# A change to a kernel

A Trainium2 kernel in raw Bass. Each change is traced through the code before it is run; then its result is given, and at the end why.

## The inputs

From the reference program:

~~~python
kernel_name = 'mk_xattn_ffn_d2_seqx_r8_8385d3'
~~~

The reference program's inputs, by name, type and shape:

~~~text
x: float32 [32, 128, 128]
ctx_1024: float32 [32, 128, 128]
L0_xattn_Wq1: float32 [16, 128, 8]
L0_xattn_bq1: float32 [16, 8]
L0_xattn_Wk1: float32 [16, 128, 8]
L0_xattn_bk1: float32 [16, 8]
L0_xattn_Wv1: float32 [16, 128, 8]
L0_xattn_bv1: float32 [16, 8]
L0_xattn_Wo1: float32 [128, 128]
L0_xattn_bo1: float32 [128]
L0_xattn_ln1_g: float32 [128]
L0_xattn_ln1_b: float32 [128]
L0_xattn_Wq2: float32 [16, 128, 8]
L0_xattn_bq2: float32 [16, 8]
L0_xattn_Wk2: float32 [16, 128, 8]
L0_xattn_bk2: float32 [16, 8]
L0_xattn_Wv2: float32 [16, 128, 8]
L0_xattn_bv2: float32 [16, 8]
L0_xattn_Wo2: float32 [128, 128]
L0_xattn_bo2: float32 [128]
L0_xattn_ln2_g: float32 [128]
L0_xattn_ln2_b: float32 [128]
L0_xattn_W_ff1: float32 [128, 256]
L0_xattn_b_ff1: float32 [256]
L0_xattn_W_ff2: float32 [256, 128]
L0_xattn_b_ff2: float32 [128]
L0_xattn_ln3_g: float32 [128]
L0_xattn_ln3_b: float32 [128]
L0_ffn_router_w: float32 [4, 128, 4]
L0_ffn_router_b: float32 [4, 4]
L0_ffn_ln_g: float32 [4, 4, 128]
L0_ffn_ln_b: float32 [4, 4, 128]
L0_ffn_w1: float32 [4, 4, 128, 512]
L0_ffn_b1: float32 [4, 4, 512]
L0_ffn_w2: float32 [4, 4, 512, 128]
L0_ffn_b2: float32 [4, 4, 128]
L1_xattn_Wk: float32 [128, 128]
L1_xattn_bk: float32 [128]
L1_xattn_Wq: float32 [128, 128]
L1_xattn_bq: float32 [128]
L1_xattn_Wv: float32 [128, 128]
L1_xattn_bv: float32 [128]
L1_xattn_Wo: float32 [128, 128]
L1_xattn_bo: float32 [128]
L1_ffn_gate_W: float32 [128, 8]
L1_ffn_W1: float32 [8, 128, 64]
L1_ffn_b1: float32 [8, 64]
L1_ffn_W2: float32 [8, 64, 128]
L1_ffn_b2: float32 [8, 128]
L1_ffn_Ws1: float32 [128, 64]
L1_ffn_bs1: float32 [64]
L1_ffn_Ws2: float32 [64, 128]
L1_ffn_bs2: float32 [128]
L1_ffn_route_scale: float32 []
~~~

## The kernel

This version passes the check below. Parts that the changes do not touch are left out, as marked.

~~~python
from contextlib import ExitStack
import numpy as np
import concourse.bass as bass
from concourse import mybir
F32 = mybir.dt.float32
F32R = mybir.dt.float32r
BF16 = mybir.dt.bfloat16
ALU = mybir.AluOpType
ACT = mybir.ActivationFunctionType
AX_X = mybir.AxisListType.X
P = 128
GB = 4
GT = GB * P
# ... lines 14 to 18 left out
C_ID, C_MQ, C_MK, C_ONE, C_HEAD = 0, P, 2 * P, 3 * P, 4 * P
# ... lines 20 to 22 left out
def Names(**things):
    return type("Names", (), things)
def some(value):
    return not isinstance(value, int) or value > 0
def held(eng, value):
    return value if isinstance(value, int) else eng.snap(value)
def group(t, g):
    return t[:, bass.ds(g * GB, GB), :]
def seq(t, g, b):
    return t[:, bass.ds(g * GB + b, 1), :]
def over_groups(eng, groups, body):
    body(0, 0, True, False)
    body(1, 1, False, False)
    with eng.Fori(0, (groups - 4) // 2) as i:
        body(2 * i + 2, 0, False, False)
        body(2 * i + 3, 1, False, False)
    body(groups - 2, 0, False, False)
    body(groups - 1, 1, False, True)
def ln_sems(sem, name):
    return Names(stats=sem(name + "_stats"), aggr=sem(name + "_aggr"), var=sem(name + "_var"),
                           root=sem(name + "_root"), norm=sem(name + "_norm"))
ROOT_STEPS = 11
MAGIC = float(0x5F3759DF)
def inverse_root(dve, s, n, t):
# ... lines 47 to 62 left out
def ln_stats(dve, s, src, t):
    for b in range(GB):
        ins = dve.bn_stats(t.st[:, b, :], src(b))
    ins.then_inc(s.stats, 1)
def ln_aggregate(dve, s, n, t):
# ... lines 68 to 80 left out
def ln_apply(dve, s, n, src, dst, t):
    dve.wait_ge(s.root, ROOT_STEPS * (n + 1))
    for b in range(GB):
        ins = dve.tensor_scalar(dst(b), src(b), t.mean[:, b:b + 1], t.rs[:, b:b + 1],
                                ALU.subtract, ALU.mult)
    ins.then_inc(s.norm, 1)
def ln_vector(dve, s, n, src, dst, t, wait_dst=None):
    ln_stats(dve, s, src, t)
    ln_aggregate(dve, s, n, t)
    inverse_root(dve, s, n, t)
    if wait_dst:
        wait_dst()
    ln_apply(dve, s, n, src, dst, t)
def diagonal(t, n, step, width):
    return bass.AP(tensor=t.tensor, offset=t.offset, ap=[list(t.ap[0]), [step, n], [1, width]])
def ln_tiles(sb, name):
    t = Names(st=sb(name + "_st", [P, GB, 6], F32), h=sb(name + "_h", [P, GB], mybir.dt.int32))
    t.sum, t.dif, t.dev, t.sq, t.mean, t.ve, t.v, t.y0, t.y1, t.y2, t.rs, t.a, t.b = (
# ... lines 99 to 105 stand in the diff
    U0 = G0 * UNITS
    S0 = G0 * GB
    C0 = (ph - 1) * NG
    LI0 = 0 if ph == 0 else NG
    SCALE = float(HD) ** -0.5
    R = HU * (HD + 1)
    with ExitStack() as ctx:
        def sb(name, shape, dt):
            return ctx.enter_context(nc.sbuf_tensor(f"{name}_{ph}", shape, dt))
# ... lines 115 to 134 left out
        OT = sb("OT", [P, GT], F32)
        Z = sb("Z", [P, GB, P], F32)
        Z2 = sb("Z2", [P, GB, P], F32)
# ... lines 138 to 143 stand in the diff
                eng.wait_ge(s.li.norm, LI0 + g + 1)
            else:
                eng.wait_ge(s.xs_ready, g + 1)
        def after_next(g):
            return not isinstance(g, int) or g + 2 < NG
# ... lines 149 to 152 left out
        block = ctx.enter_context(nc.Block())
        if cross:
            @block.sync
            def _(sp):
                def load(g, par, first, last):
                    if some(C0 + g - 1):
                        sp.wait_ge(s.c_transposed, C0 + g - 1)
                    sp.dma_start(CS[:, par, :, :], ctx_dram[bass.ds(g * GB, GB), :, :].rearrange(
                        "b s d -> s b d")).then_inc(s.c_loaded[par], 16)
                over_groups(sp, NG, load)
        @block.tensor
        def _(pe):
            def transpose_ctx(g, par):
                pe.wait_ge(s.c_loaded[par], 8 * (C0 + g - par) + 16)
                if some(G0 + g):
                    pe.wait_ge(s.v_ready, G0 + g)
                for b in range(GB):
                    ins = pe.transpose(MA[:, b * P:(b + 1) * P], CS[:, par, b, :], K.ident)
# ... lines 171 to 177 stand in the diff
                for b in range(GB):
                    ins = pe.transpose(MA[:, b * P:(b + 1) * P], XS[:, par, b, :], K.ident)
# ... lines 180 to 186 stand in the diff
                pe.wait_ge(s.q_ready, G0 + g + 1)
                pe.matmul(MA, W[:, 1, :], CT[:, par, :], start=True, stop=True).then_inc(s.k_done, 1)
# ... lines 189 to 208 left out
            def scores(g, par, u):
# ... lines 210 to 228 left out
            def weigh(g, par, u):
                b, half = u // 2, u % 2
                pe.wait_ge(s.exp_done, U0 + UNITS * g + u + 1)
                if half == 0:
                    pe.wait_ge(s.ve_ready, S0 + GB * g + b + 1)
                    if some(S0 + GB * g + b):
                        pe.wait_ge(s.on_ready, S0 + GB * g + b)
# ... lines 236 to 239 left out
            def turn_output(g, b):
                pe.wait_ge(s.os_ready, S0 + GB * g + b + 1)
                for half in range(2):
                    ins = pe.transpose(OB[:, 2 * P + half * R:2 * P + (half + 1) * R], OS[:, b % 2, half, :],
                                       K.ident[0:R, 0:R])
# ... lines 245 to 251 stand in the diff
                ins.then_inc(s.o_transposed, 1)
            def project_out(g):
                pe.wait_ge(s.ot_ready, G0 + g + 1)
                for b in range(GB):
# ... lines 256 to 261 stand in the diff
            project_q(0, 0, False)
            project_k(0, 0)
            project_v(0, 0)
            rounded_scores(0, 0, 0)
            def body(g, par, first, last):
                for u in range(UNITS):
# ... lines 268 to 280 left out
                        project_v(g + 1, 1 - par)
                    if u % 2 and (u >= 3 or not first):
# ... lines 283 to 291 stand in the diff
                        weigh(g - 1, 1 - par, UNITS - 1)
# ... lines 293 to 301 stand in the diff
                act.wait_ge(s.c_transposed, C0 + g + 1)
                if some(G0 + g - 1):
                    act.wait_ge(s.v_done, G0 + g - 1)
                act.activation(CT[:, par, :], MA, ACT.Copy).then_inc(s.ct_ready, 1)
            def xt_copy(g, par):
# ... lines 307 to 309 left out
                act.activation(XT[:, par, :], MA, ACT.Copy).then_inc(s.xt_ready, 1)
# ... lines 311 to 342 left out
            def os_copy(g, b):
# ... lines 344 to 347 left out
                act.activation(OS[:, b % 2, :, :], OB[0:R, 0:2 * P].rearrange("p (a q) -> p a q", a=2),
                               ACT.Copy).then_inc(s.os_ready, 1)
            def ot_copy(g):
                act.wait_ge(s.o_transposed, G0 + g + 1)
                if some(G0 + g):
                    act.wait_ge(s.z_done, G0 + g)
                act.activation(OT[:, :], MA, ACT.Copy).then_inc(s.ot_ready, 1)
            def exps(g, u):
                U = U0 + UNITS * g + u
                act.wait_ge(s.st_done, U + 1)
                if some(U - 1):
                    act.wait_ge(s.pv_done, U - 1)
# ... lines 360 to 365 stand in the diff
            xt_copy(0, 0)
            q_bias(0, 0)
# ... lines 368 to 370 left out
            def body(g, par, first, last):
                for u in range(UNITS):
# ... lines 373 to 376 left out
                    if u == 2 and not first:
                        ot_copy(g - 1)
                    if u == 4 and not last:
# ... lines 380 to 386 stand in the diff
                        os_copy(g - 1, GB - 1)
                    if u in (2, 4, 6):
                        os_copy(g, u // 2 - 1)
                    if u == 6 and not last:
                        q_heads(g + 1, 1 - par)
# ... lines 392 to 397 stand in the diff
                return lambda b: seq(X, g, b)
            def apply_input(g, par):
                if some(G0 + g - 1):
                    dve.wait_ge(s.x_transposed, G0 + g - 1)
                if ph == 0:
                    if some(g - 1):
                        dve.wait_ge(s.y_copied, g - 1)
                ln_apply(dve, s.li, LI0 + g, input_source(g), lambda b: XS[:, par, b:b + 1, :], tin)
            def values(g, par):
                dve.wait_ge(s.v_done, G0 + g + 1)
                if some(S0 + GB * (g - 1)):
                    dve.wait_ge(s.ve_ready, S0 + GB * (g - 1))
                dve.tensor_tensor(V[:, par, :, :], MA.rearrange("p (b d) -> p b d", b=GB),
                                  bv.unsqueeze(1).to_broadcast([P, GB, P]), ALU.add).then_inc(s.v_ready, 1)
# ... lines 412 to 418 left out
            def normalise(g, par, b):
# ... lines 420 to 424 left out
                if b == 0:
                    if some(G0 + g - 1):
                        dve.wait_ge(s.o_transposed, G0 + g - 1)
                dve.tensor_tensor(On[:, par, b, :].rearrange("p (h d) -> p h d", h=NH), o[:, :, 0:HD],
                                  rden[:, b % 2, :].unsqueeze(2).to_broadcast([P, NH, HD]),
                                  ALU.mult).then_inc(s.on_ready, 1)
            def read_output(g):
                dve.wait_ge(s.z_done, G0 + g + 1)
                if not norm_out:
                    if some(g):
# ... lines 435 to 447 stand in the diff
                ln_apply(dve, s.lo, G0 + g, lambda b: Z2[:, b, :], lambda b: Z3[:, b, :], tout)
            dve.memset(Kb[:, :, :, :].rearrange("p a r t -> p (a r t)"), 0.0).then_inc(s.zeroed, 1)
            if norm_in:
                for g in range(2):
                    ln_stats(dve, s.li, input_source(g), tin)
# ... lines 453 to 457 left out
            def body(g, par, first, last):
                for u in range(UNITS):
# ... lines 460 to 466 left out
                    if norm_in and after_next(g):
                        if u == 0:
                            ln_stats(dve, s.li, input_source(g + 2), tin)
                            ln_aggregate(dve, s.li, LI0 + g + 2, tin)
                        if u == 1:
                            inverse_root(dve, s.li, LI0 + g + 2, tin)
# ... lines 473 to 495 stand in the diff
                if ph == 1:
                    if some(G0 + g - 1):
                        pool.wait_ge(s.x_transposed, G0 + g - 1)
                    pool.tensor_copy(XS[:, par, :, :], group(Y, g)).then_inc(s.xs_ready, 1)
                if ph == 0:
                    pool.wait_ge(s.li.norm, LI0 + g + 1)
                    pool.tensor_copy(group(Y, g), XS[:, par, :, :]).then_inc(s.y_copied, 1)
            def spread(g, par, b):
                n = S0 + GB * g + b
                pool.wait_ge(s.v_ready, G0 + g + 1)
# ... lines 506 to 508 left out
                for half in range(2):
                    out = diagonal(ve[:, half, :], HU, R + HD + 1, HD)
# ... lines 511 to 523 stand in the diff
                    pool.tensor_tensor(group(Y, g), Z4[:, :, :], shift.unsqueeze(1).to_broadcast([P, GB, P]),
                                       ALU.add).then_inc(s.y_written, 1)
                else:
                    when = held(pool, G0 + g + 1)
                    pool.wait_ge(s.passed, 1)
                    pool.wait_ge(s.z_read, when)
                    pool.tensor_tensor(group(X, g), Z[:, :, :], group(X, g), ALU.add).then_inc(s.z_added, 1)
            pool.memset(Qb[:, :, :, :].rearrange("p a r t -> p (a r t)"), 0.0).then_inc(s.zeroed, 1)
            pool.memset(VE[:, :, :, :, :].rearrange("p a b h c -> p (a b h c)"), 0.0).then_inc(s.zeroed, 1)
            pool.wait_ge(s.zeroed, 3 * (ph + 1))
# ... lines 534 to 540 left out
            def body(g, par, first, last):
                spread(g, par, 1)
# ... lines 543 to 549 stand in the diff
                spread(g, par, 3)
# ... lines 551 to 664 stand in the diff
    le = L[:, :, :].unsqueeze(3).to_broadcast([P, GB, E, E])
    dve.tensor_tensor(T.gt[:, :, :, :], lj, le, ALU.is_gt).then_inc(s.select, 1)
    dve.tensor_tensor(T.ge[:, :, :, :], lj, le, ALU.is_ge).then_inc(s.select, 1)
    dve.wait_ge(s.select, k + 2)
    dve.tensor_tensor(T.ge2[:, :, :, :], T.ge[:, :, :, :],
                      tri.rearrange("p (o e j) -> p o e j", o=1, e=E).to_broadcast([P, GB, E, E]),
                      ALU.mult).then_inc(s.select, 1)
    dve.wait_ge(s.select, k + 3)
    dve.tensor_tensor(T.beat[:, :, :, :], T.gt[:, :, :, :], T.ge2[:, :, :, :], ALU.max).then_inc(s.select, 1)
    dve.wait_ge(s.select, k + 4)
    dve.tensor_reduce(T.rank[:, :, :], T.beat[:, :, :, :], AX_X, ALU.add).then_inc(s.select, 1)
    dve.wait_ge(s.select, k + 5)
    dve.tensor_scalar(T.sel[:, :, :], T.rank[:, :, :], 1.5, None, ALU.is_lt).then_inc(s.select, 1)
    dve.wait_ge(s.select, k + 6)
def select_tiles(sb, E):
    t = Names()
    t.gt, t.ge, t.ge2, t.beat = (sb(f"sel_{x}", [P, GB, E, E], F32) for x in ("gt", "ge", "ge2", "beat"))
    t.rank, t.sel = sb("sel_rank", [P, GB, E], F32), sb("sel_sel", [P, GB, E], F32)
    return t
def experts(nc, ps, s, NG, X, Y, D, K):
    NL, E, FC = D.NL, D.E, D.FC
    F = FC * P
    with ExitStack() as ctx:
        def sb(name, shape, dt):
            return ctx.enter_context(nc.sbuf_tensor("moe_" + name, shape, dt))
# ... lines 690 to 701 left out
        muS, muSb = sb("muS", [P, GB, E], F32), sb("muSb", [P, GB, E], F32)
# ... lines 703 to 709 stand in the diff
            for l in range(NL):
                over_groups(eng, NG, lambda g, par, first, last: body(l, g, par, last))
# ... lines 712 to 728 left out
        def _(pe):
# ... lines 730 to 747 left out
            def up(l, g, par, e):
# ... lines 749 to 761 left out
            def down(l, g, e):
                k = E * (NG * l + g) + e
                if some(k - 1):
                    pe.wait_ge(s.combined, k - 1)
                pe.wait_ge(s.gelu_done, FC * (k + 1))
                for b in range(GB):
                    for c in range(FC):
                        ins = pe.matmul(YB[:, e % 2, b * P:(b + 1) * P], HT[:, e % 2, c, b * P:(b + 1) * P],
                                        D.w2[:, l, e, c, :], start=c == 0, stop=c == FC - 1)
                ins.then_inc(s.y_done, 1)
# ... lines 772 to 781 left out
            def body(l, g, par, last):
                nxt = following(l, g, last)
                for e in range(E):
                    if e + 1 < E:
                        up(l, g, par, e + 1)
                    elif nxt:
                        up(*nxt, 1 - par, 0)
                    down(l, g, e)
                    if e == 0 and nxt:
                        transposes(*nxt, 1 - par)
                    if e == 1 and nxt:
                        router(*nxt, 1 - par)
            layers(pe, body)
        @block.scalar
        def _(act):
# ... lines 797 to 822 left out
            def body(l, g, par, last):
                nxt = following(l, g, last)
                for e in range(E):
                    if e + 1 < E:
                        gelu(l, g, e + 1)
                    elif nxt:
                        gelu(*nxt, 0)
                    if e == 0 and nxt:
                        high(*nxt, 1 - par)
                    if e == 2 and nxt:
                        tanh(*nxt)
            layers(act, body)
        @block.vector
# ... lines 836 to 848 stand in the diff
                if some(FC * E * (n - 1)):
# ... lines 850 to 852 left out
            def gates(l, g, par):
# ... lines 854 to 858 left out
                dve.tensor_tensor(Ls[:, :, :], RB[:, 0:GB * E].rearrange("p (b e) -> p b e", b=GB),
                                  sd[:, :].unsqueeze(2).to_broadcast([P, GB, E]), ALU.mult).then_inc(s.r_read, 1)
                dve.wait_ge(s.r_read, n + 1)
                dve.wait_ge(s.mu_ready, n + 1)
                dve.tensor_tensor(L[:, :, :], Ls[:, :, :], muSb[:, :, :], ALU.add).then_inc(s.logits, 1)
# ... lines 864 to 872 left out
            def gates_end(l, g, par):
# ... lines 874 to 883 left out
                dve.tensor_reduce(SG[:, par, :], G[:, par, :, :], AX_X, ALU.add).then_inc(s.gsum_ready, 1)
            def combine(l, g, par, e):
# ... lines 886 to 893 left out
                for b in range(GB):
                    ins = dve.scalar_tensor_tensor(
                        out=seq(Y, g, b) if e == E - 1 else ACC[:, par, b:b + 1, :],
# ... lines 897 to 908 stand in the diff
                nxt = following(l, g, last)
                for e in range(E):
                    if e == 0 and nxt:
                        norm(*nxt, 1 - par)
# ... lines 913 to 915 left out
                    if e == 1 and nxt:
# ... lines 917 to 922 stand in the diff
            def norm(l, g):
                n = NG * l + g
                pool.wait_ge(s.ln.root, ROOT_STEPS * (n + 1))
                if some(n):
                    pool.wait_ge(s.r_read, n)
                pool.tensor_tensor(sd[:, :], tl.v[:, :], tl.rs[:, :], ALU.mult).then_inc(s.sd_ready, 1)
# ... lines 929 to 940 left out
            def begin(l, g, par):
                n = NG * l + g
                pool.wait_ge(s.gsum_ready, n + 1)
                when = held(pool, E * (n - 1))
# ... lines 945 to 959 left out
            def add_to_stream(g):
                when = held(pool, E * ((NL - 1) * NG + g + 1))
# ... lines 962 to 980 left out
def last_experts(nc, ps, s, NG, X, D, K, out):
    E, H = D.E, D.H
    C = E * H // P
    HW = (C + 1) * P
    with ExitStack() as ctx:
        def sb(name, shape, dt):
            return ctx.enter_context(nc.sbuf_tensor("last_" + name, shape, dt))
# ... lines 988 to 996 left out
        sm, rsm = sb("sm", [P, GB], F32), sb("rsm", [P, GB], F32)
        XB = sb("XB", [P, 2, GB, P], F32)
        O = sb("O", [P, 2, GB, P], F32)
        tl, T = ln_tiles(sb, "t"), select_tiles(sb, E)
# ... lines 1001 to 1003 left out
        block = ctx.enter_context(nc.Block())
        @block.sync
        def _(sp):
            def body(g, par, first, last):
                sp.wait_ge(s.o_ready, g + 1)
                sp.dma_start(out[bass.ds(g * GB, GB), :, :].rearrange("b s d -> s b d"), O[:, par, :, :])\
                  .then_inc(s.stored[par], 16)
            over_groups(sp, NG, body)
            sp.wait_ge(s.stored[0], 16 * (NG // 2))
            sp.wait_ge(s.stored[1], 16 * (NG // 2))
        @block.tensor
        def _(pe):
# ... lines 1016 to 1031 left out
            def up(g, par):
# ... lines 1033 to 1056 left out
            def down(g, par):
# ... lines 1058 to 1074 left out
            def body(g, par, first, last):
                spread_gates(g, par)
                if not last:
                    up(g + 1, 1 - par)
                down(g, par)
                if after_next(g):
                    start(g + 2, par)
                if not last:
                    transpose_gates(g + 1)
                if after_next(g):
                    router(g + 2, par)
            over_groups(pe, NG, body)
        @block.scalar
        def _(act):
# ... lines 1089 to 1126 left out
            def body(g, par, first, last):
                if not last:
                    gelu(g + 1, 1 - par)
                if after_next(g):
                    high(g + 2, par)
                if not last:
                    gates(g + 1, 1 - par)
                if after_next(g):
                    expo(g + 2)
            over_groups(act, NG, body)
        @block.vector
        def _(dve):
            def norm(g, par):
                def free():
                    if some(g - 1):
                        dve.wait_ge(s.x_transposed, g - 1)
# ... lines 1143 to 1205 left out
            def body(g, par, first, last):
                apply(g, par)
                if after_next(g):
                    norm(g + 2, par)
                if not last:
                    gates(g + 1)
                result(g, par)
                if after_next(g):
                    low(g + 2, par)
                if not last:
                    split_gates(g + 1, 1 - par)
            over_groups(dve, NG, body)
        @block.gpsimd
        def _(pool):
            def body(g, par, first, last):
                when = held(pool, g - 1)
                pool.wait_ge(s.passed, 1)
                if some(when):
                    pool.wait_ge(s.o_ready, when)
                pool.tensor_tensor(XB[:, par, :, :], group(X, g), D.bs2.unsqueeze(1).to_broadcast([P, GB, P]),
                                   ALU.add).then_inc(s.xb_ready, 1)
# ... lines 1227 to 1234 stand in the diff
LAST_SEMS = ("w_high w_split x_transposed xh_ready xl_ready r_done ex_ready ex_read sig_ready score_ready select "
             "ss_ready sm_ready rsm_ready gate_ready g_transposed gt_ready gl_ready g_spread gated h_done gelu_done "
             "y_done xb_ready o_ready")
ROWS = ["bv0", "bo0", "bv1", "bo1", "bv2", "bo2", "g1", "s1", "g2", "s2", "g3", "s3", "b_ff2", "bs2"]
COLS = [("bq", 3), ("bk", 3), ("b_ff1", 2), ("scale", 1)]
def build(nc, A, dims):
    NB, NL, E0, FC0, E1, H1 = dims
    NG = NB // GB
    with ExitStack() as ctx:
        def sb(name, shape, dt=F32):
            return ctx.enter_context(nc.sbuf_tensor(name, shape, dt))
        def sem(name):
            return ctx.enter_context(nc.semaphore(name))
        def sems(prefix, names):
            return Names(**{n: sem(prefix + n) for n in names.split()})
        X, Y = sb("X", [P, NB, P]), sb("Y", [P, NB, P])
# ... lines 1251 to 1255 left out
        wf1, wf2 = sb("wf1", [P, 2 * P]), sb("wf2", [P, 2, P])
        mrw, mrb = sb("mrw", [P, NL, E0]), sb("mrb", [P, NL * E0])
        mcol = sb("mcol", [P, (2 + FC0) * NL * E0])
        lw1, lw2, lws2 = sb("lw1", [P, E1 * H1 + P]), sb("lw2", [P, E1 * H1 // P, P]), sb("lws2", [P, P])
        lgw, lb1, lb2 = sb("lgw", [P, E1]), sb("lb1", [P, E1 * H1 // P + 1]), sb("lb2", [P, P])
# ... lines 1261 to 1276 stand in the diff
        for n, k in COLS:
            col[n] = cols[:, at:at + k]
            at += k
        NE = NL * E0
        K = Names(
            ident=const[:, C_ID:C_ID + P], ones=const[:, C_ONE:C_ONE + P], head=const[:, C_HEAD:C_HEAD + 4],
# ... lines 1283 to 1287 left out
        with nc.Block() as block:
            @block.sync
            def _(sp):
                loads = [(const, A.const), (X, A.x.rearrange("b s d -> s b d")), (wa, A.wa), (rows, A.rows),
                         (cols, A.cols), (wf1, A.wf1), (wf2, A.wf2)]
                for dst, src in loads:
                    sp.dma_start(dst[:], src).then_inc(early, 16)
                for dst, src in small:
                    sp.dma_start(dst[:], src).then_inc(later, 16)
            @block.vector
            def _(dve):
                dve.wait_ge(early, 16 * 7)
                dve.tensor_copy(cb[:, :], const[:, 0:3 * P]).then_inc(cast, 1)
                dve.wait_ge(cast, 1)
# ... lines 1302 to 1308 stand in the diff
                mw1, mw2, mb2 = (large.enter_context(nc.sbuf_tensor(n, list(w.shape), F32))
                                 for n, w in (("mw1", A.mw1), ("mw2", A.mw2), ("mb2", A.mb2)))
                with nc.Block() as block:
                    @block.sync
# ... lines 1313 to 1322 stand in the diff
                    shift=mcol[:, NE:2 * NE], b1=mcol[:, 2 * NE:], b2=mb2), K)
        last_experts(nc, ps, sl, NG, X, Names(
            E=E1, H=H1, w1=lw1[:, :], w2=lw2, ws2=lws2[:, :], gw=lgw[:, :], b1=lb1, b2=lb2[:, :],
            bs2=row["bs2"], scale=col["scale"], spread=const[:, C_END:]), K, A.out)
# ... lines 1327 to 1338 left out
def kernel(**inputs):
    import concourse.bacc as _bacc
    from concourse.bass_utils import run_bass_kernel_spmd as _run
    I = {k: np.asarray(v) for k, v in inputs.items()}
    x = I["x"]
    NB = x.shape[0]
    NL, E0, _, F0 = I["L0_ffn_w1"].shape
    FC0 = F0 // P
    E1, _, H1 = I["L1_ffn_W1"].shape
# ... lines 1348 to 1384 left out
    A = Names(**{k: nc.dram_tensor(k + "_d", v.shape, F32, kind="ExternalInput").ap()
                           for k, v in arrays.items()})
    A.out = nc.dram_tensor("out_d", x.shape, F32, kind="ExternalOutput").ap()
# ... lines 1388 to 1390 left out
~~~

## The check

Each version is built for the chip and then run in the instruction-level simulator with its race detector on. The run must end, and the outputs must be finite and agree with the reference within bounds. A version can fail by a data race, a semaphore race, a deadlock, NaN or inf, wrong values, a read of memory that it has not written, or a refusal by the build. The simulator fills memory that was never written with NaN and refuses most reads of bytes that still belong to an earlier tile. The race detector takes semaphore waits and drains, with what follows from them, as order. Queue order serves between TensorE's matmuls and transposes, except in the row-tile case below; on another engine it does not order a compute instruction's write after an earlier compute instruction's read, whatever the distance. It also counts as data races, when nothing orders them, two engines on one PSUM bank and 32-partition quadrant, reads included; two matmuls from different row tiles of one tiling mode into one bank and quadrant; and two Pool instructions in which different Q7 cores both read or both write the same 16 partitions, the cores being counted from each operand's start partition. A wait on an engine's compute instruction covers its earlier compute instructions. Most reads of SBUF or PSUM bytes last written under another tensor's name are refused, padding included.

## Change 1, to the kernel above

~~~diff
--- before.py
+++ after.py
@@ -99,7 +99,7 @@
         sb(f"{name}_{x}", [P, GB], F32)
         for x in ("sum", "dif", "dev", "sq", "mean", "ve", "v", "y0", "y1", "y2", "rs", "a", "b"))
     return t
-def attention(nc, ps, s, ph, NG, X, Y, W, bq, bk, bv, bo, gain, shift, ctx_dram, K, causal):
+def attention(nc, ps, s, ph, NG, X, Y, W, bq, bk, bv, bo, gain, shift, ctx_dram, K, causal, ff=None):
     cross = ctx_dram is not None
     norm_in, norm_out = ph != 1, ph != 2
     G0 = ph * NG
@@ -138,6 +138,12 @@
         Z3 = sb("Z3", [P, GB, P], F32)
         Z4 = sb("Z4", [P, GB, P], F32)
         tin, tout = ln_tiles(sb, "ti"), ln_tiles(sb, "to")
+        if ff:
+            YS = sb("YS", [P, 2, GB, P], F32)
+            YT = sb("YT", [P, GT], F32)
+            RT = sb("RT", [P, 2, GT], F32)
+            F, F2, F3, F4, F5 = (sb(n, [P, GB, P], F32) for n in ("F", "F2", "F3", "F4", "F5"))
+            tff = ln_tiles(sb, "tf")
         SA, ST, MA, OB = ps[:, 0:2, :], ps[:, 2:6, :], ps[:, 6, :], ps[:, 7, :]
         def wait_source(eng, g):
             if norm_in:
@@ -171,7 +177,9 @@
                 ins.then_inc(s.c_transposed, 1)
             def transpose_x(g, par):
                 wait_source(pe, g)
-                if cross:
+                if ff and some(g - 2):
+                    pe.wait_ge(s.yt_ready, g - 2)
+                elif cross:
                     pe.wait_ge(s.ct_ready, C0 + g + 1)
                 elif some(G0 + g):
                     pe.wait_ge(s.v_ready, G0 + g)
@@ -180,7 +188,9 @@
                 ins.then_inc(s.x_transposed, 1)
             def project_q(g, par, after_out):
                 pe.wait_ge(s.xt_ready, G0 + g + 1)
-                if after_out:
+                if ff and some(g - 2):
+                    pe.wait_ge(s.f_read, g - 2)
+                elif after_out:
                     pe.wait_ge(s.z_read, G0 + g - 1)
                 pe.matmul(MA, W[:, 0, :], XT[:, par, :], start=True, stop=True).then_inc(s.q_done, 1)
             def project_k(g, par):
@@ -245,7 +255,9 @@
                 ins.then_inc(s.ob_turned, 1)
             def transpose_out(g, par, next_x):
                 pe.wait_ge(s.on_ready, GB * (G0 + g + 1))
-                if next_x:
+                if ff and some(g) and not (isinstance(g, int) and g == NG - 1):
+                    pe.wait_ge(s.relu, 2 * g - 1)
+                elif next_x:
                     pe.wait_ge(s.xt_ready, G0 + g + 3)
                 for b in range(GB):
                     ins = pe.transpose(MA[:, b * P:(b + 1) * P], On[:, par, b, :], K.ident)
@@ -256,6 +268,23 @@
                     ins = pe.matmul(MA[:, b * P:(b + 1) * P], OT[:, b * P:(b + 1) * P], W[:, 3, :],
                                     start=True, stop=True)
                 ins.then_inc(s.z_done, 1)
+            def ff_turn(f, par, bank_read, count):
+                pe.wait_ge(s.ys_ready, f + 1)
+                pe.wait_ge(bank_read, count)
+                for b in range(GB):
+                    ins = pe.transpose(MA[:, b * P:(b + 1) * P], YS[:, par, b, :], K.ident)
+                ins.then_inc(s.y_turned, 1)
+            def ff_up(f, c, bank_read, count):
+                pe.wait_ge(s.yt_ready, f + 1)
+                pe.wait_ge(bank_read, count)
+                pe.matmul(MA, ff.w1[:, c * P:(c + 1) * P], YT[:, :], start=True, stop=True).then_inc(s.up, 1)
+            def ff_down(f):
+                pe.wait_ge(s.relu, 2 * f + 2)
+                for b in range(GB):
+                    for c in range(2):
+                        ins = pe.matmul(MA[:, b * P:(b + 1) * P], RT[:, c, b * P:(b + 1) * P], ff.w2[:, c, :],
+                                        start=c == 0, stop=c == 1)
+                ins.then_inc(s.down, 1)
             if cross:
                 transpose_ctx(0, 0)
             transpose_x(0, 0)
@@ -283,9 +312,24 @@
                         turn_output(*sequence_before(g, u))
                     if u == 2 and not first:
                         transpose_out(g - 1, 1 - par, not last)
-                    if u == 3 and not first:
+                    feed = ff and some(g - 1)
+                    if u == 3 and feed:
+                        ff_up(g - 2, 1, s.z_read, G0 + g)
+                    scores(g, par, u)
+                    if u == 0 and feed:
+                        if last:
+                            ff_turn(g - 2, par, s.v_ready, G0 + g + 1)
+                        else:
+                            ff_turn(g - 2, par, s.ct_ready, C0 + g + 2)
+                    if u == 1 and feed:
+                        if last:
+                            ff_up(g - 2, 0, s.yt_ready, g - 1)
+                        else:
+                            ff_up(g - 2, 0, s.xt_ready, G0 + g + 2)
+                    if u == 2 and not first:
                         project_out(g - 1)
-                    scores(g, par, u)
+                    if u == 3 and feed:
+                        ff_down(g - 2)
                     if u > 0:
                         weigh(g, par, u - 1)
                     elif not first:
@@ -293,9 +337,21 @@
             over_groups(pe, NG, body)
             weigh(NG - 1, 1, UNITS - 1)
             turn_output(NG - 1, GB - 1)
-            pe.wait_ge(s.z_read, G0 + NG - 1)
+            if ff:
+                pe.wait_ge(s.f_read, NG - 2)
+            else:
+                pe.wait_ge(s.z_read, G0 + NG - 1)
             transpose_out(NG - 1, 1, False)
             project_out(NG - 1)
+            if ff:
+                for f in (NG - 2, NG - 1):
+                    if f == NG - 2:
+                        ff_turn(f, f % 2, s.z_read, G0 + NG)
+                    else:
+                        ff_turn(f, f % 2, s.f_read, f)
+                    ff_up(f, 0, s.yt_ready, f + 1)
+                    ff_up(f, 1, s.relu, 2 * f + 1)
+                    ff_down(f)
         @block.scalar
         def _(act):
             def ct_copy(g, par):
@@ -360,6 +416,16 @@
                 act.activation(PT[:, u % 2, :, :].rearrange("p h q -> p (h q)"),
                                ST[:, 2 * (u % 2):2 * (u % 2) + 2, :].rearrange("p a n -> p (a n)"),
                                ACT.Exp, scale=SCALE).then_inc(s.exp_done, 1)
+            def yt_copy(f):
+                act.wait_ge(s.y_turned, f + 1)
+                if some(f):
+                    act.wait_ge(s.up, 2 * f)
+                act.activation(YT[:, :], MA, ACT.Copy).then_inc(s.yt_ready, 1)
+            def relu(f, c):
+                act.wait_ge(s.up, 2 * f + c + 1)
+                if some(f):
+                    act.wait_ge(s.down, f)
+                act.activation(RT[:, c, :], MA, ACT.Relu, bias=ff.b1[:, c:c + 1]).then_inc(s.relu, 1)
             act.wait_ge(s.zeroed, 3 * (ph + 1))
             if cross:
                 ct_copy(0, 0)
@@ -380,7 +446,14 @@
                         q_bias(g + 1, 1 - par)
                     if u == 5 and not last:
                         k_bias(g + 1, 1 - par)
+                    feed = ff and some(g - 1)
+                    if u == 3 and feed:
+                        relu(g - 2, 1)
                     exps(g, u)
+                    if u == 0 and feed:
+                        yt_copy(g - 2)
+                    if u == 1 and feed:
+                        relu(g - 2, 0)
                     if u == 5 and not last:
                         k_heads(g + 1, 1 - par)
                     if u == 0 and not first:
@@ -392,6 +465,11 @@
             over_groups(act, NG, body)
             os_copy(NG - 1, GB - 1)
             ot_copy(NG - 1)
+            if ff:
+                for f in (NG - 2, NG - 1):
+                    yt_copy(f)
+                    relu(f, 0)
+                    relu(f, 1)
         @block.vector
         def _(dve):
             def input_source(g):
@@ -435,13 +513,26 @@
                         dve.wait_ge(s.z_added, g)
                 dve.tensor_tensor(Z[:, :, :], MA.rearrange("p (b d) -> p b d", b=GB),
                                   bo.unsqueeze(1).to_broadcast([P, GB, P]), ALU.add).then_inc(s.z_read, 1)
-                if norm_out:
-                    if ph == 0:
-                        dve.wait_ge(s.y_copied, g + 1)
-                    dve.wait_ge(s.z_read, G0 + g + 1)
-                    dve.tensor_tensor(Z2[:, :, :], Z[:, :, :], group(Y, g), ALU.add).then_inc(s.z_summed, 1)
-                    dve.wait_ge(s.z_summed, G0 + g + 1)
-                    ln_stats(dve, s.lo, lambda b: Z2[:, b, :], tout)
+            def add_residual(g):
+                if ph == 0:
+                    dve.wait_ge(s.y_copied, g + 1)
+                dve.wait_ge(s.z_read, G0 + g + 1)
+                dve.tensor_tensor(Z2[:, :, :], Z[:, :, :], group(Y, g), ALU.add).then_inc(s.z_summed, 1)
+                dve.wait_ge(s.z_summed, G0 + g + 1)
+                ln_stats(dve, s.lo, lambda b: Z2[:, b, :], tout)
+            def ff_read(f):
+                dve.wait_ge(s.down, f + 1)
+                dve.tensor_tensor(F[:, :, :], MA.rearrange("p (b d) -> p b d", b=GB),
+                                  ff.b2.unsqueeze(1).to_broadcast([P, GB, P]), ALU.add).then_inc(s.f_read, 1)
+            def ff_residual(f, par):
+                dve.wait_ge(s.f_read, f + 1)
+                dve.tensor_tensor(F2[:, :, :], F[:, :, :], YS[:, par, :, :], ALU.add).then_inc(s.f_summed, 1)
+                dve.wait_ge(s.f_summed, f + 1)
+                ln_stats(dve, s.lf, lambda b: F2[:, b, :], tff)
+            def ff_apply(f):
+                if some(f):
+                    dve.wait_ge(s.f_scaled, f)
+                ln_apply(dve, s.lf, f, lambda b: F2[:, b, :], lambda b: F3[:, b, :], tff)
             def apply_output(g):
                 if some(G0 + g):
                     dve.wait_ge(s.z_scaled, G0 + g)
@@ -473,23 +564,43 @@
                         if u == 2:
                             apply_input(g + 2, par)
                     if not first:
+                        if u == 2:
+                            read_output(g - 1)
+                        if u == 3 and norm_out:
+                            add_residual(g - 1)
+                        if u == 4 and norm_out:
+                            ln_aggregate(dve, s.lo, G0 + g - 1, tout)
+                        if u == 5 and norm_out:
+                            inverse_root(dve, s.lo, G0 + g - 1, tout)
+                    if u == 6 and not last:
+                        values(g + 1, 1 - par)
+                    if u == 6 and norm_out and not first:
+                        apply_output(g - 1)
+                    if ff and some(g - 1):
                         if u == 3:
-                            read_output(g - 1)
-                        if u == 5 and norm_out:
-                            ln_aggregate(dve, s.lo, G0 + g - 1, tout)
-                        if u == 6 and norm_out:
-                            inverse_root(dve, s.lo, G0 + g - 1, tout)
-                        if u == 7 and norm_out:
-                            apply_output(g - 1)
-                    if u == 7 and not last:
-                        values(g + 1, 1 - par)
+                            ff_read(g - 2)
+                        if u == 4:
+                            ff_residual(g - 2, par)
+                        if u == 6:
+                            ln_aggregate(dve, s.lf, g - 2, tff)
+                        if u == 7:
+                            inverse_root(dve, s.lf, g - 2, tff)
+                            ff_apply(g - 2)
             over_groups(dve, NG, body)
             normalise(NG - 1, 1, GB - 1)
             read_output(NG - 1)
             if norm_out:
+                add_residual(NG - 1)
                 ln_aggregate(dve, s.lo, G0 + NG - 1, tout)
                 inverse_root(dve, s.lo, G0 + NG - 1, tout)
                 apply_output(NG - 1)
+            if ff:
+                for f in (NG - 2, NG - 1):
+                    ff_read(f)
+                    ff_residual(f, f % 2)
+                    ln_aggregate(dve, s.lf, f, tff)
+                    inverse_root(dve, s.lf, f, tff)
+                    ff_apply(f)
         @block.gpsimd
         def _(pool):
             def source(g, par):
@@ -511,13 +622,39 @@
                     ins = pool.tensor_tensor(out, V[:, par, b, half * 64:half * 64 + 64].rearrange(
                         "p (h d) -> p h d", h=HU), K.ones[:, 0:64].rearrange("p (h d) -> p h d", h=HU), ALU.mult)
                 ins.then_inc(s.ve_ready, 1)
-            def output(g):
+            def ff_output(f):
+                pool.wait_ge(s.lf.norm, f + 1)
+                if some(f):
+                    pool.wait_ge(s.f_shifted, f)
+                pool.tensor_tensor(F4[:, :, :], F3[:, :, :], ff.gain.unsqueeze(1).to_broadcast([P, GB, P]),
+                                   ALU.mult).then_inc(s.f_scaled, 1)
+                pool.wait_ge(s.f_scaled, f + 1)
+                if some(f):
+                    pool.wait_ge(s.f_added, f)
+                pool.tensor_tensor(F5[:, :, :], F4[:, :, :], ff.shift.unsqueeze(1).to_broadcast([P, GB, P]),
+                                   ALU.add).then_inc(s.f_shifted, 1)
+                when = held(pool, f + 1)
+                pool.wait_ge(s.passed, 1)
+                pool.wait_ge(s.f_shifted, when)
+                pool.tensor_tensor(group(X, f), F5[:, :, :], group(X, f), ALU.add).then_inc(s.f_added, 1)
+            def output(g, par):
                 if norm_out:
-                    if some(G0 + g):
+                    if ff:
+                        if some(g):
+                            pool.wait_ge(s.ys_ready, g)
+                    elif some(G0 + g):
                         pool.wait_ge(s.y_written, G0 + g)
                     pool.wait_ge(s.lo.norm, G0 + g + 1)
                     pool.tensor_tensor(Z4[:, :, :], Z3[:, :, :], gain.unsqueeze(1).to_broadcast([P, GB, P]),
                                        ALU.mult).then_inc(s.z_scaled, 1)
+                    if ff:
+                        pool.wait_ge(s.z_scaled, G0 + g + 1)
+                        if some(g - 1):
+                            pool.wait_ge(s.f_summed, g - 1)
+                        pool.tensor_tensor(YS[:, par, :, :], Z4[:, :, :],
+                                           shift.unsqueeze(1).to_broadcast([P, GB, P]), ALU.add)\
+                            .then_inc(s.ys_ready, 1)
+                        return
                     when = held(pool, G0 + g + 1)
                     pool.wait_ge(s.passed, 1)
                     pool.wait_ge(s.z_scaled, when)
@@ -543,7 +680,7 @@
                 if ph == 1 and after_next(g):
                     source(g + 2, par)
                 if not norm_out and not first:
-                    output(g - 1)
+                    output(g - 1, 1 - par)
                 spread(g, par, 2)
                 if ph == 0 and after_next(g):
                     source(g + 2, par)
@@ -551,114 +688,14 @@
                 if not last:
                     spread(g + 1, 1 - par, 0)
                 if norm_out and not first:
-                    output(g - 1)
+                    output(g - 1, 1 - par)
+                if ff and some(g - 1):
+                    ff_output(g - 2)
             over_groups(pool, NG, body)
-            output(NG - 1)
-def feed_forward(nc, ps, s, NG, X, Y, W1, W2, b1, b2, gain, shift, K):
-    with ExitStack() as ctx:
-        def sb(name, shape, dt):
-            return ctx.enter_context(nc.sbuf_tensor("ff_" + name, shape, dt))
-        YS = sb("YS", [P, 2, GB, P], F32)
-        YT = sb("YT", [P, 2, GT], F32)
-        RT = sb("RT", [P, 2, 2, GT], F32)
-        Z = sb("Z", [P, 2, GB, P], F32)
-        Z2 = sb("Z2", [P, 2, GB, P], F32)
-        Z3 = sb("Z3", [P, GB, P], F32)
-        Z4 = sb("Z4", [P, GB, P], F32)
-        Z5 = sb("Z5", [P, GB, P], F32)
-        t1, t2 = ln_tiles(sb, "t1"), ln_tiles(sb, "t2")
-        block = ctx.enter_context(nc.Block())
-        @block.tensor
-        def _(pe):
-            def up(g, par):
-                pe.wait_ge(s.ys, g + 1)
-                if some(g - 1):
-                    pe.wait_ge(s.yt, g - 1)
-                for b in range(GB):
-                    ins = pe.transpose(ps[:, par, b * P:(b + 1) * P], YS[:, par, b, :], K.ident)
-                ins.then_inc(s.yT, 1)
-                pe.wait_ge(s.yt, g + 1)
-                if some(g):
-                    pe.wait_ge(s.relu, g)
-                for c in range(2):
-                    ins = pe.matmul(ps[:, 2 + c, :], W1[:, c * P:(c + 1) * P], YT[:, par, :], start=True, stop=True)
-                ins.then_inc(s.up, 1)
-            def down(g, par):
-                pe.wait_ge(s.relu, g + 1)
-                if some(g - 1):
-                    pe.wait_ge(s.z, g - 1)
-                for b in range(GB):
-                    for c in range(2):
-                        ins = pe.matmul(ps[:, 4 + par, b * P:(b + 1) * P], RT[:, par, c, b * P:(b + 1) * P],
-                                        W2[:, c, :], start=c == 0, stop=c == 1)
-                ins.then_inc(s.down, 1)
-            def body(g, par, first, last):
-                if not last:
-                    up(g + 1, 1 - par)
-                down(g, par)
-            up(0, 0)
-            over_groups(pe, NG, body)
-        @block.scalar
-        def _(act):
-            def body(g, par, first, last):
-                act.wait_ge(s.yT, g + 1)
-                if some(g - 1):
-                    act.wait_ge(s.up, g - 1)
-                act.activation(YT[:, par, :], ps[:, par, :], ACT.Copy).then_inc(s.yt, 1)
-                act.wait_ge(s.up, g + 1)
-                if some(g - 1):
-                    act.wait_ge(s.down, g - 1)
-                for c in range(2):
-                    ins = act.activation(RT[:, par, c, :], ps[:, 2 + c, :], ACT.Relu, bias=b1[:, c:c + 1])
-                ins.then_inc(s.relu, 1)
-            over_groups(act, NG, body)
-        @block.vector
-        def _(dve):
-            def read(g, par):
-                dve.wait_ge(s.down, g + 1)
-                if some(g - 1):
-                    dve.wait_ge(s.zadd, g - 1)
-                dve.tensor_tensor(Z[:, par, :, :], ps[:, 4 + par, :].rearrange("p (b d) -> p b d", b=GB),
-                                  b2.unsqueeze(1).to_broadcast([P, GB, P]), ALU.add).then_inc(s.z, 1)
-            def body(g, par, first, last):
-                read(g, par)
-                dve.wait_ge(s.zadd, g + 1)
-                def free():
-                    if some(g):
-                        dve.wait_ge(s.zscale, g)
-                ln_vector(dve, s.l1, g, lambda b: Z2[:, par, b, :], lambda b: Z3[:, b, :], t1, free)
-                dve.wait_ge(s.xadd, g + 1)
-                ln_vector(dve, s.l2, g, lambda b: seq(X, g, b), lambda b: seq(Y, g, b), t2)
-            over_groups(dve, NG, body)
-        @block.gpsimd
-        def _(pool):
-            def stage(g, par):
-                if some(g - 1):
-                    pool.wait_ge(s.yT, g - 1)
-                pool.tensor_copy(YS[:, par, :, :], group(Y, g)).then_inc(s.ys, 1)
-            def body(g, par, first, last):
-                if not last:
-                    stage(g + 1, 1 - par)
-                when = held(pool, g + 1)
-                pool.wait_ge(s.passed, 1)
-                pool.wait_ge(s.z, when)
-                pool.tensor_tensor(Z2[:, par, :, :], Z[:, par, :, :], group(Y, g), ALU.add).then_inc(s.zadd, 1)
-                pool.wait_ge(s.l1.norm, g + 1)
-                if some(g):
-                    pool.wait_ge(s.zshift, g)
-                pool.tensor_tensor(Z4[:, :, :], Z3[:, :, :], gain.unsqueeze(1).to_broadcast([P, GB, P]),
-                                   ALU.mult).then_inc(s.zscale, 1)
-                pool.wait_ge(s.zscale, g + 1)
-                if some(g):
-                    pool.wait_ge(s.xadd, g)
-                pool.tensor_tensor(Z5[:, :, :], Z4[:, :, :], shift.unsqueeze(1).to_broadcast([P, GB, P]),
-                                   ALU.add).then_inc(s.zshift, 1)
-                when = held(pool, g + 1)
-                pool.wait_ge(s.passed, 1)
-                pool.wait_ge(s.zshift, when)
-                pool.tensor_tensor(group(X, g), Z5[:, :, :], group(X, g), ALU.add).then_inc(s.xadd, 1)
-            stage(0, 0)
-            over_groups(pool, NG, body)
+            output(NG - 1, 1)
+            if ff:
+                ff_output(NG - 2)
+                ff_output(NG - 1)
 def select_two(dve, s, n, E, L, T, tri):
     k = 6 * n
     lj = L[:, :, :].unsqueeze(2).to_broadcast([P, GB, E, E])
@@ -703,7 +740,7 @@
         Ls, L = sb("Ls", [P, GB, E], F32), sb("L", [P, GB, E], F32)
         SL, S2 = sb("SL", [P, GB, E], F32), sb("S2", [P, GB], F32)
         Dl, TH, HG = (sb(x, [P, GB, E], F32) for x in ("Dl", "TH", "HG"))
-        tl, T = ln_tiles(sb, "t"), select_tiles(sb, E)
+        tl, t0, T = ln_tiles(sb, "t"), ln_tiles(sb, "t0"), select_tiles(sb, E)
         HB, YB, TP, RB = ps[:, 0:4, :], ps[:, 4:6, :], ps[:, 6, :], ps[:, 7, :]
         block = ctx.enter_context(nc.Block())
         def layers(eng, body):
@@ -836,13 +873,19 @@
         def _(dve):
             def norm(l, g, par):
                 n = NG * l + g
-                if l:
+                if not l:
+                    when = held(dve, g + 1)
+                    dve.wait_ge(s.passed, 1)
+                    dve.wait_ge(s.l0.norm, when)
+                else:
                     if some(E * (n - NG + 1)):
                         dve.wait_ge(s.combined, E * (n - NG + 1))
                 def free():
                     if some(n - 1):
                         dve.wait_ge(s.x_transposed, n - 1)
                 ln_vector(dve, s.ln, n, lambda b: seq(Y, g, b), lambda b: XS[:, par, b:b + 1, :], tl, free)
+            def first_norm(g):
+                ln_vector(dve, s.l0, g, lambda b: seq(X, g, b), lambda b: seq(Y, g, b), t0)
             def low(l, g, par):
                 n = NG * l + g
                 dve.wait_ge(s.xh_ready, n + 1)
@@ -897,12 +940,14 @@
                         in0=YB[:, e % 2, b * P:(b + 1) * P].unsqueeze(1), scalar=G[:, par, b, e:e + 1],
                         in1=ACC[:, par, b:b + 1, :], op0=ALU.mult, op1=ALU.add)
                 ins.then_inc(s.combined, 1)
+            first_norm(0)
             prepare(dve, 0)
             dve.wait_ge(s.fold_done, 1)
             dve.tensor_tensor(B1[:, :], RB[:, 0:NL * E * FC], D.b1, ALU.add).then_inc(s.fold_read, 1)
             dve.tensor_copy(RS[:, :], TP[:, 0:NL * E]).then_inc(s.fold_read, 1)
             norm(0, 0, 0)
             low(0, 0, 0)
+            first_norm(1)
             gates(0, 0, 0)
             gates_end(0, 0, 0)
             def body(l, g, par, last):
@@ -917,6 +962,8 @@
                         gates(*nxt, 1 - par)
                     if e == 2 and nxt:
                         gates_end(*nxt, 1 - par)
+                    if e == 2 and l == 0 and (not isinstance(g, int) or g + 2 < NG):
+                        first_norm(g + 2)
             layers(dve, body)
         @block.gpsimd
         def _(pool):
@@ -1227,8 +1274,8 @@
             over_groups(pool, NG, body)
 ATT_SEMS = ("zeroed c_transposed ct_ready x_transposed xt_ready q_done q_ready qx_ready k_done k_ready kx_ready "
             "v_done v_ready ve_ready sa_done max_done st_done exp_done pv_done os_ready ob_turned rden_ready "
-            "on_ready o_transposed ot_ready z_done z_read z_summed z_added z_scaled y_written y_copied xs_ready")
-FF_SEMS = "ys yT yt up relu down z zadd zscale zshift xadd"
+            "on_ready o_transposed ot_ready z_done z_read z_summed z_added z_scaled y_written y_copied xs_ready "
+            "ys_ready y_turned yt_ready up relu down f_read f_summed f_scaled f_shifted f_added")
 MOE_SEMS = ("w_scaled w_high w_split fold_done fold_read x_transposed xh_ready xl_ready r_done r_read sd_ready "
             "mus_ready mu_ready logits select sel_logits sel_sum delta_ready th_ready th_read gate_ready "
             "gsum_ready acc_step b2_scaled combined h_done gelu_done y_done x_added")
@@ -1261,16 +1308,14 @@
         ps = ctx.enter_context(nc.psum_tensor("ps", [P, 8, 512], F32))
         early, later, cast = sem("early"), sem("later"), sem("cast")
         sa = sems("a_", ATT_SEMS)
-        sa.li, sa.lo = ln_sems(sem, "a_li"), ln_sems(sem, "a_lo")
+        sa.li, sa.lo, sa.lf = ln_sems(sem, "a_li"), ln_sems(sem, "a_lo"), ln_sems(sem, "a_lf")
         sa.c_loaded = [sem("a_c_loaded0"), sem("a_c_loaded1")]
-        sf = sems("f_", FF_SEMS)
-        sf.l1, sf.l2 = ln_sems(sem, "f_l1"), ln_sems(sem, "f_l2")
         sm = sems("m_", MOE_SEMS)
-        sm.ln = ln_sems(sem, "m_ln")
+        sm.ln, sm.l0 = ln_sems(sem, "m_ln"), ln_sems(sem, "m_l0")
         sl = sems("l_", LAST_SEMS)
         sl.ln = ln_sems(sem, "l_ln")
         sl.stored = [sem("l_stored0"), sem("l_stored1")]
-        for s in (sa, sa.li, sa.lo, sf, sf.l1, sf.l2, sm, sm.ln, sl, sl.ln):
+        for s in (sa, sa.li, sa.lo, sa.lf, sm, sm.ln, sm.l0, sl, sl.ln):
             s.passed = cast
         row = {n: rows[:, i, :] for i, n in enumerate(ROWS)}
         col, at = {}, 0
@@ -1302,7 +1347,9 @@
         for ph in range(3):
             attention(nc, ps, sa, ph, NG, X, Y, wa[:, ph, :, :], col["bq"][:, ph:ph + 1],
                       col["bk"][:, ph:ph + 1], row[f"bv{ph}"], row[f"bo{ph}"],
-                      row[f"g{ph + 1}"], row[f"s{ph + 1}"], A.ctx if ph else None, K, ph == 0)
+                      row[f"g{ph + 1}"], row[f"s{ph + 1}"], A.ctx if ph else None, K, ph == 0,
+                      Names(w1=wf1, w2=wf2, b1=col["b_ff1"], b2=row["b_ff2"], gain=row["g3"], shift=row["s3"])
+                      if ph == 1 else None)
             if ph != 1:
                 continue
             with ExitStack() as large:
@@ -1313,10 +1360,6 @@
                     def _(sp):
                         for dst, src in ((mw1, A.mw1), (mw2, A.mw2), (mb2, A.mb2)):
                             sp.dma_start(dst[:], src).then_inc(later, 16)
-                feed_forward(nc, ps, sf, NG, X, Y, wf1, wf2, col["b_ff1"], row["b_ff2"], row["g3"], row["s3"], K)
-                with nc.Block() as block:
-                    @block.sync
-                    def _(sp):
                         sp.wait_ge(later, 16 * (len(small) + 3))
                 experts(nc, ps, sm, NG, X, Y, Names(
                     NL=NL, E=E0, FC=FC0, w1=mw1, w2=mw2, rw=mrw[:, :, :], rb=mrb, gain=mcol[:, 0:NE],
~~~

### Trace

**Step 1. Hunks in order.**
- `attention` gains `ff`; for it, new SBUF tiles YS, YT, RT, F to F5 and `tff`.
- PE: `transpose_x`, `project_q` and `transpose_out` get different waits before writing MA (bank 6); new `ff_turn`, `ff_up`, `ff_down` also write MA; `project_out` moves behind `scores` at u=2; new tail.
- ACT: `yt_copy` and `relu` read MA.
- DVE: `read_output` moves to u=2, `add_residual` is split off, `values` moves to u=6; new `ff_read`, `ff_residual`, `ff_apply`.
- Pool: `ff_output` added; phase 1 `output` writes YS, not Y.
- `feed_forward` is removed; experts get `t0` and `first_norm`, with semaphores `l0`.
- Semaphore lists, the call and the weight-load block change.

**Step 2. Does every MA write wait for the last MA reader?** Take a middle trip, g=4, so f=2.
- u=0: `ff_turn(2)` waits `ct_ready >= C0+6`, which is `ct_copy(5)`, and `ys_ready >= 3`.
- `transpose_x(5)` waits `yt_ready >= 3`; `yt_copy(2)` is increment 3.
- `ff_up(2,0)` waits `xt_ready >= G0+6`, which is `xt_copy(5)`.
- `transpose_out(3)` waits `relu >= 2*3-1 = 5`. Two per f gives 4 after f=1, so 5 is `relu(2,0)`.
- `project_out(3)` waits `ot_ready >= G0+4`, the copy of that same transpose.
- `ff_up(2,1)` waits `z_read >= G0+4`, which is `read_output(3)`.
- `ff_down(2)` waits `relu >= 6`.
- `project_q(5)` waits `f_read >= 3`, which is `ff_read(2)`.
- `project_k` waits `q_ready`, and the next `transpose_ctx(6)` waits `v_ready >= G0+6`, which is `values(5)`.

The chain has no gap. The call places of `transpose_ctx` and `transpose_x` (lines 268 to 280) are left out; the waits fit u=0 and u=1.

**Step 3. First and last trips.** At g=1, `feed` is `some(0)`, false. `transpose_x(2)` and `project_q(2)` see `some(0)` and take the old branches; `transpose_out(0)` takes `next_x`. At g=2 feed starts with f=0: `transpose_x(3)` needs `yt_ready >= 1`, `transpose_out(1)` needs `relu >= 1`, `project_q(3)` needs `f_read >= 1`. All agree.

Last trip, g=NG-1: no context or x transpose follows, so `ff_turn(NG-3)` waits `v_ready >= G0+NG`, and `ff_up(...,0)` waits `yt_ready >= NG-2`, both the right last reader. The tail waits `f_read >= NG-2`, that is `ff_read(NG-3)`, before `transpose_out(NG-1)`. Then `ff_turn(NG-2)` waits `z_read >= G0+NG`; `ff_up(f,1)` waits `relu >= 2f+1`; `ff_turn(NG-1)` waits `f_read >= NG-1`. Each is exact.

**Step 4. Can the engines wait in a ring?** ACT at u=0 does `exps(g,0)`, then `yt_copy`, then `os_copy(g-1,3)`. PE issues `scores(g,0)`, `ff_turn`, then the weigh that `os_copy` needs: same order. ACT at u=2 does `ot_copy` before `exps(g,2)`; PE does `transpose_out`, `scores(g,2)`, `project_out`: `ot_copy` needs only the transpose. At u=3, `ff_up(...,1)` stands before `scores(g,3)` and `relu(...,1)` before `exps(g,3)`; `ff_down` follows `scores`.

DVE at u=2 waits `z_done`, given after `scores(g,2)`. If `scores` needs a maximum from DVE, that must precede `read_output`; lines 460 to 466, which stand ahead of it in the body, are left out. `values` at u=6 likewise needs `project_v` not to depend on later DVE work; its place is left out too. The printed lines show no cycle.

Pool at the end of body g: `output(g-1)` needs `lo.norm` from DVE u=6; `ff_output(g-2)` needs `lf.norm` from u=7. Neither needs a later Pool instruction, since `ff_apply(f)` asks only `f_scaled >= f`.

**Step 5. YS, YT and RT reuse.** `output(g)` writes `YS[g%2]` after `f_summed >= g-1`, which is `ff_residual(g-2)`; that follows `ff_read`, hence `down`, hence the PE transpose of that slot. Parities: `output(g-1, 1-par)`, `ff_turn(g-2, par)` and `ff_residual(g-2, par)` agree. DVE reads YS without waiting on `ys_ready`, but `down` follows PE's `ys_ready` wait. YT is rewritten after `up >= 2f`, both matmuls of f-1; RT after `down >= f`.

**Step 6. Same-engine reuse on DVE, where queue order is not enough.** F: `ff_read(f)` rewrites it after DVE has waited `f_summed >= f`, the earlier reader. F2: `ff_residual(f)` rewrites what `ff_apply(f-1)` read; `dve.wait_ge(s.f_read, f + 1)` waits on a DVE instruction later than that apply, and so covers it. The same wait covers `tff` statistics and mean. Z2: `add_residual` waits `z_read >= G0+g+1`, later than the previous `apply_output`. Z: the previous `z_summed` was waited on. The Trainium skill's VectorE page says that the DRAIN does not make a same-engine read after write safe; F to F2 and F2 to `ln_stats` each carry a semaphore wait, as asked.

**Step 7. Pool buffers.** F3 is kept by `f_scaled`, F4 by `f_shifted >= f`, F5 by `f_added >= f`. Z4 in phase 1 is rewritten after `ys_ready >= g`; the new YS write waits `z_scaled >= G0+g+1`. `y_written` now counts only in phase 0, where G0 is 0, and nothing printed elsewhere waits on it.

**Step 8. Removed block: who makes X and Y?** X gets the feed-forward result in `ff_output`, with row g3 and s3 as before. Y was the norm of X; now `first_norm` writes it. `norm(0,g)` waits `l0.norm >= g+1`. Preamble: `first_norm(0)` before `norm(0,0,0)`, `first_norm(1)` before the loop. Body g: `norm(0,g+1)` at e=0 needs `first_norm(g+1)`, made at e=2 of body g-1. The last, NG-1, comes in body NG-3. `t0` reuse: that `l0.norm` wait in body g precedes `first_norm(g+2)`. Within `experts`, X is written later only by `add_to_stream`, which waits for last-layer `combined`, a later DVE instruction than these reads.

**Step 9. Operands and space.** `ff_read` has one PSUM input; GpSimd touches only SBUF. The `start` of one column block clears the bank's bits, but the PSUM page's hazard needs an open second group, and `ff_down` closes each b before the next. wf1, wf2, rows and cols are in the seven `early` loads. The weight wait `later` now stands behind its own loads and before experts. Phase 1 grows by about 20.8 KB per partition; the total cannot be formed. Semaphores: 22 leave, 21 come.

**Step 10. Weighing.** No fault was found. The riskiest new access is `ff_up(g-2,1)` writing MA between `read_output` and `relu`; `ff_up(g - 2, 1, s.z_read, G0 + g)` closes it. What remains is the left-out placing of PE and DVE work around u=2 and u=6, and the SBUF total. The forecast is a pass.

Verdict before the run: it passes the check (chance of passing: 82 in 100).

### Result

The version passed the check.

## Why change 1 passed

A near version deadlocked:

~~~text
DeadlockException: Deadlock detected!
simulate(): machine quiescent with 42 timeline(s) still parked — deadlock:
  core 0 I-5413: parked on SemWait { wait: SyncWait { sync_type: semaphore, id: 140, ant_name: Some("a_relu"), wait_mode: sem_ge_imm, wait_value: Some(13), wait_reg: None }, receive_overhead_ns: 29 }
  core 0 I-6078: parked on SemWait { wait: SyncWait { sync_type: semaphore, id: 126, ant_name: Some("a_o_transposed"), wait_mode: sem_ge_imm, wait_value: Some(16), wait_reg: None }, receive_overhead_ns: 4 }
[cut]
~~~

From that version to this one:

~~~diff
--- before.py
+++ after.py
@@ -256,5 +256,5 @@
             def transpose_out(g, par, next_x):
                 pe.wait_ge(s.on_ready, GB * (G0 + g + 1))
-                if ff and some(g):
+                if ff and some(g) and not (isinstance(g, int) and g == NG - 1):
                     pe.wait_ge(s.relu, 2 * g - 1)
                 elif next_x:
~~~

The place that could most easily break is the tail's last `transpose_out(NG - 1, 1, False)`. `not (isinstance(g, int) and g == NG - 1)` keeps it clear of the relu wait. With `next_x` False it takes neither branch, and bank MA is guarded by `pe.wait_ge(s.f_read, NG - 2)` just before it.

The near version lacks that exemption. Its message prints `a_relu` 13 and `a_o_transposed` 16. The code gives 13 = 2·7−1, so g = 7 and NG = 8, and 16 = G0+g+1 = 8+7+1 for `ot_copy(NG - 1)`. The message names neither engine; by the code these are PE and ACT.

By the end of the groups, relu has run for f = 0 to 5, which is 12 increments. The 13th is `relu(6, 0)`, which ACT issues after `ot_copy(NG - 1)`. That copy waits for the 16th `o_transposed`, which PE gives only after its relu wait. So each waits for the other.

Inside the groups the wait can be met: at g = 7, `transpose_out(6, ...)` waits for relu 11, which is `relu(5, 0)`, issued at u=1. The deciding rule is from the code: an engine's queue order, and which increment a count stands for. The simulator's pass settles nothing about the chip.

The trace in hindsight. The forecast was right. Steps 2 and 3 carry it: the chain of last MA readers was counted correctly, the tail's `f_read >= NG-2` included. No step mentions the exemption for g = NG-1. Step 4, which looks for rings, never orders ACT's tail (`ot_copy`, then `yt_copy` and `relu`) against PE's, which is where the near version hung. Step 10 names another access as the riskiest.

Step 9 is false in "22 leave, 21 come". `FF_SEMS` has 11 names and l1, l2 bring 10, so 21 leave; 11 new names and lf, l0 bring 21.

Step 4 rested on left-out placing of `values`' source and the maxima on DVE, and step 2 on that of the transposes. The pass settles these doubts and the SBUF total for this build and simulator.

To carry over. When a wait written for a steady loop also runs in a peeled tail, find which instruction gives its count there, and check that the other engine does not issue that instruction behind a wait on the very work being held.
